# A change to a kernel

A Trainium2 kernel in raw Bass. Each change is traced through the code before it is run; then its result is given, and at the end why.

## The inputs

The reference program's inputs, by name, type and shape:

~~~text
L0_attn_x: float32 [4, 1024, 128]
L0_attn_Wqkv: float32 [128, 384]
L0_attn_Wproj: float32 [128, 128]
L0_ffn_Wg: float32 [128, 512]
L0_ffn_bg: float32 [512]
L0_ffn_Wu: float32 [128, 512]
L0_ffn_bu: float32 [512]
L0_ffn_Wd: float32 [512, 128]
L0_ffn_bd: float32 [128]
L0_ffn_Wq: float32 [128, 512]
L0_ffn_keys: float32 [4, 64, 2, 64]
L0_ffn_down_embed: float32 [512, 128]
L0_ffn_up_embed: float32 [512, 128]
~~~

## The kernel

This version passes the check below. Parts that the changes do not touch are left out, as marked.

~~~python
import numpy as np
import concourse.bass as bass
from concourse import mybir
from contextlib import ExitStack
F32 = mybir.dt.float32
BF16 = mybir.dt.bfloat16
ALU = mybir.AluOpType
ACT = mybir.ActivationFunctionType
AX = mybir.AxisListType
START = 1
B, T, D = 4, 1024, 128
H, DH = 16, 8
F = 512
NEXP, NKEYS, RH, KPH = 512, 64, 4, 8
HALF = D // 2
P = 128
NT = T // P
CHUNK = 512
NC = T // CHUNK
TPC = CHUNK // P
NF = F // P
PAIRS = H // 2
GROUPS = H // 4
XI = NEXP // NKEYS
# ... lines 25 to 30 left out
NCAND = 20
def max_units(c):
    units = []
    for i in range(c * TPC, (c + 1) * TPC):
        for k0 in range(0, P * (i + 1), CHUNK):
            w = min(CHUNK, P * (i + 1) - k0)
            n = max(1, CHUNK // w)
            units += [(i, k0, w, list(range(h + e, h + 2 * n, 2))) for h in range(0, H, 2 * n) for e in range(2)]
    return units
def exp_units(c):
    return [(g, kt, u, max(0, kt - c * TPC) * P)
            for g in range(GROUPS) for kt in range((c + 1) * TPC) for u in range(2)]
def next_tasks():
    tasks = [("xT", c) for c in range(NC)]
# ... lines 45 to 50 left out
def mlp_tasks():
    tasks = [(kind, c, f) for c in range(NC) for kind in ("down", "gate") for f in range(NF)]
    return tasks + [("up", c, f) for c in range(NC) for f in range(NF)]
NEXT = {t: k for k, t in enumerate(next_tasks())}
NNEXT = len(NEXT)
# ... lines 56 to 124 stand in the diff
                if (self.j if is_next(phase, t) else self.i) is not None and not (self.i is None and phase != "M")]
    def batch(self, phase, t):
        return self.j if is_next(phase, t) else self.i
FIRST = Pass(None, 0)
NFIRST = len(FIRST.work)
NWORK = len(Pass(0, 1).work)
ALONE = [("ln",), ("xn", 0), ("xT", 0), ("xn", 1), ("xT", 1)]
for _n in range(NT + 1):
    if _n < NT:
        ALONE.append(("qkv", _n))
    if _n >= 1:
        ALONE += [("split", _n - 1), ("parts", _n - 1)]
# ... lines 137 to 144 stand in the diff
    def begin(self, p):
        if p.i is not None:
            self.first = self.first or self.n
            self.base = self.first + p.i * self.per
        self.n = 0
    def mark(self, ins):
        ins.then_inc(self.sem, 1)
        self.n += 1
        return self.n
    def need(self, n):
        self.engine.wait_ge(self.sem, START + self.base + n)
# ... lines 156 to 158 left out
def build(nc, x, wqkv, wproj, wg, bg, wu, bu, wd, bd, wq, keys, down, up, rope, out):
    ctx = ExitStack()
    with ctx:
        def sb(name, shape, dt=F32):
            return ctx.enter_context(nc.sbuf_tensor(name, shape, dt))
        def sem(name):
            return ctx.enter_context(nc.semaphore(name))
# ... lines 166 to 173 left out
        wproj_sb = sb("wproj_sb", [P, D])
        wg_sb = sb("wg_sb", [P, F])
        wu_sb = sb("wu_sb", [P, F])
        wd_sb = sb("wd_sb", [P, NF, D])
        up_sb = sb("up_sb", [P, NF, D])
# ... lines 179 to 182 left out
        bd_sb = sb("bd_sb", [P, 1])
# ... lines 184 to 197 left out
        xn = sb("xn", [P, NT, D])
# ... lines 199 to 205 left out
        parts = sb("parts", [P, 2, 3, 2 * D], BF16)
# ... lines 207 to 218 left out
        negmaxT = sb("negmaxT", [3 * H, CHUNK], BF16)
# ... lines 220 to 224 left out
        yT = sb("yT", [P, CHUNK])
        sgate = sb("sgate", [P, NC, NF, CHUNK])
        hT = sgate
        sexp = sb("sexp", [P, NC, NF, CHUNK])
        gT = sexp
        sim = sb("sim", [P, 2 * RH, NKEYS])
        simx = sb("simx", [P, RH, XI])
        top = sb("top", [P, 2 * RH, KPH])
        cand = sb("cand", [P, RH, NCAND])
        best = sb("best", [P, RH, KPH])
        ND = RH * (KPH + XI + NKEYS)
        dif = sb("dif", [P, ND])
        edif = sb("edif", [P, ND])
        zsum = sb("zsum", [P, RH])
        zinv = sb("zinv", [P, RH])
        exz = sb("exz", [P, RH, XI])
        ssum = sb("ssum", [P, RH, XI, NKEYS])
        wsum = sb("wsum", [P, RH, XI * NKEYS])
        coef4 = wsum
        inside = sb("inside", [P, RH])
# ... lines 245 to 250 stand in the diff
        work = ctx.enter_context(nc.psum_tensor("work", [P, CHUNK], F32))
        mbank = ctx.enter_context(nc.psum_tensor("mbank", [P, 2, CHUNK], F32))
        sbank = ctx.enter_context(nc.psum_tensor("sbank", [P, 2, 2, CHUNK], F32))
        ybank = ctx.enter_context(nc.psum_tensor("ybank", [P, CHUNK], F32))
# ... lines 255 to 267 left out
        work_filled = sem("work_filled")
        work_copied = sem("work_copied")
# ... lines 270 to 288 left out
        dif_ready = sem("dif_ready")
        edif_ready = sem("edif_ready")
        zinv_ready = sem("zinv_ready")
        pairs_ready = sem("pairs_ready")
        weighed = sem("weighed")
        clipped_ready = sem("clipped_ready")
        kept_ready = sem("kept_ready")
        coef_ready = sem("coef_ready")
# ... lines 297 to 305 left out
        NU = [len(exp_units(c)) for c in range(NC)]
        NM = [len(max_units(c)) for c in range(NC)]
# ... lines 308 to 314 left out
        def copied(e, p, t):
            e.wait_ge(work_copied, START + p.base + p.work[t] + 1)
        def filled_before(e, p, t=None):
            e.wait_ge(work_filled, START + p.base + (p.work[t] + 1 if t else 0))
# ... lines 319 to 323 left out
        def _(sp):
# ... lines 325 to 344 left out
            def run(p, rows, next_rows, out_rows):
# ... lines 346 to 366 left out
                if j is not None:
# ... lines 368 to 380 left out
                    for hh in range(2):
                        r = HALF * hh + KQ
                        sp.dma_start(qs[r:r + 3, :, :], zero_rows[:, :, :].to_broadcast([3, PAIRS, T])).then_inc(parts_loaded, 16)
# ... lines 384 to 393 left out
            sp.wait_ge(out_stored, START + B * NC * 16)
        @block.gpsimd
        def _(pool):
# ... lines 397 to 400 left out
            for m in (ident, identb):
                g.affine_select(out=m[:, :], in_=m[:, :], pattern=[[-1, P]], compare_op=ALU.not_equal, fill=1.0,
                                base=0, channel_multiplier=1).then_inc(consts_made, 1)
            g.affine_select(out=mask_qk[:, :], in_=mask_qk[:, :], pattern=[[-1, P]], compare_op=ALU.is_ge,
                            fill=MASKED, base=0, channel_multiplier=1).then_inc(consts_made, 1)
            g.affine_select(out=mask_kq[:, :], in_=mask_kq[:, :], pattern=[[1, P]], compare_op=ALU.is_ge,
                            fill=MASKED, base=0, channel_multiplier=-1).then_inc(consts_made, 1)
# ... lines 408 to 416 left out
            pool.wait_ge(weights_loaded, 16 * NLOAD)
            pool.wait_ge(consts_made, NCONST)
            for s in (var_ready, rstd_ready, rot_ready, pairs_ready, weighed, coef_ready, pool_steps):
# ... lines 420 to 426 stand in the diff
                    g.tensor_tensor(vareps[:, :], meanvar[:, :, 1], eps[:, :], ALU.add).then_inc(var_ready, 1)
                    pool.wait_ge(var_ready, START + b + 1)
                    g.tensor_tensor(rstd[:, :], vareps[:, :], half_neg[:, :], ALU.pow).then_inc(rstd_ready, 1)
                elif kind == "qkv":
# ... lines 431 to 445 left out
                elif kind == "sim":
                    copied(pool, p, ("sim", n))
                    pool.wait_ge(kept_ready, START + (b * NT + n) * RH)
                    for h in range(RH):
                        g.tensor_tensor(ssum[:, h, :, :],
# ... lines 451 to 457 stand in the diff
                        zinv[:, :].unsqueeze(2).to_broadcast([P, RH, XI]), ALU.mult))
                    steps.need(k)
                    ey = edif[:, RH * (KPH + XI):].rearrange("p (h j) -> p h j", h=RH)
                    for h in range(RH):
                        g.tensor_tensor(wsum[:, h, :].rearrange("p (i j) -> p i j", i=XI),
# ... lines 463 to 469 stand in the diff
                    filled_before(pool, p, ("experts", n // TPC - 1, NF - 1) if n >= TPC else None)
                    c = n % TPC
                    pool.wait_ge(clipped_ready, START + b * NT + n + 1)
                    k = steps.mark(g.tensor_tensor(coef[:, c, :], coef4[:, 0, :], coef4[:, 1, :], ALU.add))
                    steps.need(k)
                    g.tensor_tensor(coef[:, c, NEXP - 1:NEXP], coef[:, c, NEXP - 1:NEXP], clipped[:, :], ALU.add)\
                        .then_inc(coef_ready, 1)
                    pool.wait_ge(coef_ready, START + b * NT + n + 1)
            def run(p):
                steps.begin(p)
# ... lines 480 to 486 stand in the diff
                steps.end(p)
            run(FIRST)
            with pool.Fori(0, B - 1) as i:
# ... lines 490 to 492 left out
        def _(act):
            a = nc.scalar
            for n, dst in enumerate(SETUP):
                act.wait_ge(setup_filled, n + 1)
                a.activation(dst, work[:, 0:dst.shape[-1]], ACT.Copy).then_inc(setup_copied, 1)
            act.wait_ge(weights_loaded, 16 * NLOAD)
            act.wait_ge(consts_made, NCONST)
            for s in (yT4_ready, edif_ready, probs_ready, next_read_scalar, work_copied):
# ... lines 501 to 507 stand in the diff
                    a.activation(negmaxT[:, :], workb[0:3 * H, 0:CHUNK], ACT.Copy).then_inc(work_copied, 1)
                elif kind == "sim":
                    n = t[1]
                    act.wait_ge(dif_ready, START + b * NT + n)
                    act.wait_ge(pairs_ready, START + (b * NT + n) * RH)
                    a.activation(sim[:, :, :], work[:, :].rearrange("p (g k) -> p g k", k=NKEYS), ACT.Copy)\
                        .then_inc(work_copied, 1)
                elif kind == "weights":
                    n = t[1]
                    act.wait_ge(dif_ready, START + b * NT + n + 1)
                    act.wait_ge(weighed, START + (b * NT + n) * RH)
                    a.activation(edif[:, :], dif[:, :], ACT.Exp).then_inc(edif_ready, 1)
                elif kind == "ycopy":
                    k = t[1] * GROUPS + t[2]
                    act.wait_ge(probs_used, START + b * PRODS + (sum(NU[:t[1]]) + (t[2] + 1) * NU[t[1]] // GROUPS) // 2)
                    filled_before(act, p, ("y", (k - 1) // GROUPS, (k - 1) % GROUPS) if k else None)
# ... lines 524 to 535 stand in the diff
                    a.activation(sexp[:, c, f, :], src, ACT.Silu).then_inc(next_read_scalar, 1)
                else:
                    a.activation(sgate[:, c, f, :], src, ACT.Silu, bias=bg_sb[:, f:f + 1])\
                        .then_inc(next_read_scalar, 1)
            def exponentials(p, c, n):
                gr, kt, u, q0 = exp_units(c)[n]
                k = sum(NU[:c]) + n
                act.wait_ge(scores_filled, START + p.i * UNITS + k + 1)
                act.wait_ge(probs_used, START + p.i * PRODS + max(k // 2 + 1 - NPT // 2, 0))
# ... lines 545 to 560 stand in the diff
            run(LAST)
        @block.vector
        def _(dve):
            v = nc.vector
            TOP_STEPS = 1 + 2 * RH + 4 + 2 + RH + 2
            steps = Steps(dve, dve_steps, NT + 3 * NT + (1 + 3) + (2 + 3) + NT * TOP_STEPS + NC * GROUPS)
            dve.wait_ge(weights_loaded, 16 * NLOAD)
# ... lines 568 to 624 stand in the diff
                    dve.wait_ge(x_loaded, START + 16 * (b + 1))
                    for n in range(NT):
                        k = steps.mark(v.bn_stats(stats[:, n, :], xin[:, n, :]))
# ... lines 628 to 631 left out
                elif kind == "xn":
# ... lines 633 to 635 left out
                    for m in range(n * TPC, (n + 1) * TPC):
                        v.tensor_scalar(xn[:, m, :], xin[:, m, :], meanvar[:, m, 0:1], rstd[:, m:m + 1],
                                        ALU.subtract, ALU.mult).then_inc(xn_ready, 1)
# ... lines 639 to 652 left out
                elif kind == "split":
# ... lines 654 to 664 left out
                    v.tensor_tensor(pt[:, 2, :], rest[:, :], pt[:, 1, :], ALU.subtract).then_inc(parts_ready, 1)
# ... lines 666 to 672 left out
            def up_product(b, t):
                _, c, f = t
                next_ready(dve, b, t)
                v.scalar_tensor_tensor(out=hT[:, c, f, :], in0=mbank[:, next_bank(t), :], scalar=bu_sb[:, f:f + 1],
                                       in1=sgate[:, c, f, :], op0=ALU.add, op1=ALU.mult)\
                    .then_inc(next_read_vector, 1)
            def task(p, phase, t):
# ... lines 680 to 686 stand in the diff
                        .then_inc(work_copied, 1)
                elif kind == "y":
                    gr = t[2]
                    wv = work[:, :].rearrange("p (n j d) -> p n j d", n=TPC, j=4)
                    k = steps.mark(v.reciprocal(yinv[:, :, :], wv[:, :, :, DH]))
                    steps.need(k)
                    v.tensor_tensor(ytm[:, :, 4 * gr:4 * gr + 4, :], wv[:, :, :, 0:DH],
                                    yinv[:, :, :].unsqueeze(3).to_broadcast([P, TPC, 4, DH]), ALU.mult)\
                        .then_inc(work_copied, 1)
                elif kind == "outT":
                    c = t[1]
                    dve.wait_ge(res_loaded, START + 16 * (b * NC + c + 1))
# ... lines 699 to 710 stand in the diff
                v.tensor_reduce(pmax[:, it, k0 // CHUNK, heads[0]:heads[-1] + 1:2],
                                mbank[:, k % 2, 0:w * len(heads)].rearrange("p (h w) -> p h w", w=w),
                                axis=AX.X, op=ALU.max).then_inc(max_read, 1)
            def negated(p, c):
                dve.wait_ge(max_read, START + p.i * MUNITS + sum(NM[:c + 1]))
                n = slice(c * TPC, (c + 1) * TPC)
                m = pmax[:, n, 0, :]
                if c > 0:
                    k = steps.mark(v.tensor_tensor(mrest[:, :, :], m, pmax[:, n, 1, :], ALU.max))
                    steps.need(k)
                    m = mrest[:, :, :]
                k = steps.mark(v.tensor_scalar(rmax[:, :, :], m, -1.0, None, ALU.mult))
                steps.need(k)
                filled_before(dve, p, ("negmaxT", c - 1) if c else None)
                pj = [ap.rearrange("p n (j e) -> p n e j", e=2) for ap in (rmax[:, :, :], mrest[:, :, :])]
                k = steps.mark(v.tensor_copy(negmax[:, :, :, 0, :], pj[0]))
                steps.need(k)
                k = steps.mark(v.tensor_tensor(pj[1], pj[0], negmax[:, :, :, 0, :], ALU.subtract))
                steps.need(k)
                k = steps.mark(v.tensor_copy(negmax[:, :, :, 1, :], pj[1]))
# ... lines 731 to 755 stand in the diff
                run(loop_pass(i))
            run(LAST)
        @block.tensor
        def _(pe):
            t_ = nc.tensor
# ... lines 761 to 763 left out
            def setup_done(ins):
                nonlocal n
                ins.then_inc(setup_filled, 1)
# ... lines 767 to 770 left out
            for h in range(RH):
                setup_done(t_.transpose(work[:, 0:P], wq_sb[:, h, :, :].rearrange("p a n -> p (a n)"), ident[:, :]))
                setup_done(t_.transpose(work[:, 0:NKEYS], keys_sb[:, h, :, :].rearrange("k a n -> k (a n)"), ident[0:NKEYS, 0:NKEYS]))
                for s in range(2):
                    r = slice(HALF * s, HALF * (s + 1))
                    setup_done(t_.matmul(work[:, 0:NKEYS], wqT[r, :], keysT[r, :], start=True, stop=True))
            for s in (work_filled, max_filled, scores_filled, probs_used, next_filled):
                pe.sem_inc(s, START)
# ... lines 779 to 787 stand in the diff
                    for n in range(TPC):
                        ins = t_.transpose(workb[:, n * P:(n + 1) * P], negmax_pad[:, n, :], identb[:, :])
                elif kind == "sim":
                    n = t[1]
                    if phase == "M":
                        pe.wait_ge(xnT_moved, START + 16 * (b + 1))
                    ins = t_.matmul(work[:, :], xnT[:, n * P:(n + 1) * P],
                                    wsim[:, :, :, :].rearrange("p a h k -> p (a h k)"), start=True, stop=True)
                elif kind == "y":
                    k = t[1] * GROUPS + t[2]
                    pe.wait_ge(yT4_ready, START + b * NC * GROUPS + k + 1)
                    for n in range(TPC):
                        ins = t_.transpose(work[:, n * P:(n + 1) * P], yT4[:, n * P:(n + 1) * P], ident[:, :])
                elif kind == "yT":
                    for n in range(TPC):
                        ins = t_.transpose(work[:, n * P:(n + 1) * P],
                                           ytm[:, n, :, :].rearrange("p h d -> p (h d)"), ident[:, :])
                elif kind == "experts":
                    pe.wait_ge(coef_ready, START + b * NT + (t[1] + 1) * TPC)
# ... lines 807 to 818 stand in the diff
                ins.then_inc(work_filled, 1)
            def ahead(b, t):
# ... lines 821 to 824 left out
                else:
                    before = [u for u in NEXT if NEXT[u] == k - 2][0]
                    if READER[before] == "scalar":
                        pe.wait_ge(next_read_scalar, START + b * NREAD["scalar"] + reads(before))
                    else:
                        pe.wait_ge(next_read_vector, START + b * NREAD["vector"] + reads(before))
                if kind == "xT":
                    pe.wait_ge(xn_ready, START + b * NT + (n + 1) * TPC)
                    for m in range(TPC):
                        ins = t_.transpose(bank[:, m * P:(m + 1) * P], xn[:, n * TPC + m, :], ident[:, :])
                elif kind == "qkv":
                    if n % TPC == 0:
                        pe.wait_ge(next_read_vector, START + b * NREAD["vector"] + reads(("xT", n // TPC)))
                    ins = t_.matmul(bank[:, 0:3 * D], xnT_next[:, n * P:(n + 1) * P], wqkv_sb[:, :],
                                    start=True, stop=True)
                elif kind == "parts":
                    pe.wait_ge(parts_ready, START + b * NT + n + 1)
                    for a in range(2):
                        for s in range(3):
                            m = 3 * a + s
                            ins = t_.transpose(mbankb[k % 2][:, m * P:(m + 1) * P],
                                               parts[:, n % 2, s, a * D:(a + 1) * D], identb[:, :])
                else:
                    w = {"down": downT, "gate": wg_sb, "up": wu_sb}[kind]
                    ins = t_.matmul(bank, w[:, n * P:(n + 1) * P], xnT[:, tokens(t[1])], start=True, stop=True)
                ins.then_inc(next_filled, 1)
            def side(p, phase, k):
                for t in p.side(phase, k):
                    if t in NEXT:
                        ahead(p.j, t)
                    else:
                        task(p, phase, t)
            def max_unit(i, k, unit):
                it, k0, w, heads = unit
                if k >= 2:
                    pe.wait_ge(max_read, START + i * MUNITS + k - 1)
                elif k == 0:
                    pe.wait_ge(next_read_vector, START + (i + 1) * NREAD["vector"])
                for s, h in enumerate(heads):
                    r = slice(HALF * (h % 2), HALF * (h % 2) + ROWS)
                    diag = k0 + w == P * (it + 1)
                    ins = t_.matmul(mbank[:, k % 2, s * w:(s + 1) * w], qs[r, h // 2, it * P:(it + 1) * P],
                                    ks[r, h // 2, k0:k0 + w], start=True, stop=not diag)
                    if diag:
                        ins = t_.matmul(mbank[:, k % 2, (s + 1) * w - P:(s + 1) * w], identb[:, :],
                                        mask_qk[:, :], start=False, stop=True)
                ins.then_inc(max_filled, 1)
            def scores(i, c, k, unit):
                gr, kt, u, q0 = unit
                pe.wait_ge(probs_ready, START + i * UNITS + max(k - 1, 0))
                for j in range(2):
                    r = slice(HALF * j, HALF * j + ROWS)
                    diag = kt >= c * TPC
                    ins = t_.matmul(sbank[:, k % 2, j, q0:CHUNK], ks[r, 2 * gr + u, kt * P:(kt + 1) * P],
                                    qs[r, 2 * gr + u, c * CHUNK + q0:(c + 1) * CHUNK],
                                    start=True, stop=not diag)
                    if diag:
                        ins = t_.matmul(sbank[:, k % 2, j, q0:q0 + P], identb[:, :], mask_kq[:, :],
                                        start=False, stop=True)
                ins.then_inc(scores_filled, 1)
            def values(i, c, k, unit):
                gr, kt, _, q0 = unit
                pe.wait_ge(probs_ready, START + i * UNITS + k + 2)
                if kt == 0:
                    pe.wait_ge(yT4_ready, START + i * NC * GROUPS + c * GROUPS + gr)
                last = kt == (c + 1) * TPC - 1
                for j in range(4):
                    v0 = (4 * gr + j) * (DH + 1)
# ... lines 893 to 919 stand in the diff
                        if t in NEXT:
# ... lines 921 to 932 stand in the diff
                    if p.j is not None:
                        ahead(p.j, t)
                    side(p, "M", k)
# ... lines 936 to 958 left out
~~~

## The check

Each version is built for the chip and then run in the instruction-level simulator with its race detector on. The run must end, and the outputs must be finite and agree with the reference within bounds. A version can fail by a data race, a semaphore race, a deadlock, NaN or inf, wrong values, a read of memory that it has not written, or a refusal by the build. The simulator fills memory that was never written with NaN and refuses most reads of bytes that still belong to an earlier tile.

## Change 1, to the kernel above

~~~diff
--- before.py
+++ after.py
@@ -56,69 +56,91 @@
 NMLP = len(mlp_tasks())
 READER = {t: "scalar" if t[0] in ("down", "gate") else "vector" for t in NEXT}
 NREAD = {e: sum(r == e for r in READER.values()) for e in ("scalar", "vector")}
-RETRIEVAL = ("sim", "weights", "zsum", "keep")
+RETRIEVAL = [("sim", 0), ("cand", 1), ("best", 2), ("dif", 3), ("weights", 4), ("zsum", 5.5), ("zinv", 6.5),
+             ("keep", 9), ("inside", 14), ("clip", 15)]
+STAGES = [kind for kind, _ in RETRIEVAL]
 def reads(t):
     return sum(READER[u] == READER[t] for u in NEXT if NEXT[u] <= NEXT[t])
+EARLY = 14
+PHASES = [("B", len(max_units(0)), 0.7), ("E", EARLY, 0.7), ("C", len(exp_units(0)), 2.4), ("G", 8, 1.0),
+          ("D", len(exp_units(1)), 1.25), ("M", NMLP, 1.0)]
 def build_slots():
     slots = {}
+    line, now, begin = [], 0.0, {}
+    for phase, steps, length in PHASES:
+        begin[phase] = now
+        for k in range(steps):
+            line.append((now, phase, k))
+            now += length
+    total = now
     def put(phase, step, *tasks):
         slots.setdefault((phase, step), []).extend(tasks)
-    for n, stages in enumerate(RETRIEVE_AT):
-        for kind, (phase, step) in zip(RETRIEVAL, stages):
-            put(phase, step, (kind, n))
+    def put_at(time, *tasks):
+        time %= total
+        _, phase, k = next((e for e in line if e[0] >= time), line[0])
+        put(phase, k, *tasks)
+    for n, (phase, start, slack) in enumerate(RETRIEVE_AT):
+        for kind, after in RETRIEVAL:
+            at = begin[phase] + start + (after if after < 7 else after + slack)
+            if kind == "keep":
+                for h in range(RH):
+                    put_at(at + 1.2 * h, (kind, n, h))
+            else:
+                put_at(at, (kind, n))
     u = [len(exp_units(c)) for c in range(NC)]
     for e in range(NF):
-        put("C", 6 + e, ("experts", 0, e))
-        put("D", 30 + 3 * e, ("experts", 1, e))
+        put_at(begin["C"] + EXPERTS_AT[0] + 2.4 * e, ("experts", 0, e))
+        put_at(begin["D"] + EXPERTS_AT[1] + 2.5 * e, ("experts", 1, e))
+        for c in range(NC):
+            put("B", 4 + 20 * c + 4 * e, ("hidden", c, e))
     for g in range(GROUPS):
         at = (g + 1) * u[0] // GROUPS + 1
-        put(*(("C", at) if at < u[0] else ("D", 0)), ("ycopy", 0, g))
-        put(*(("C", at + 1) if at < u[0] else ("D", 1)), ("y", 0, g))
+        put(*(("C", at) if at < u[0] else ("G", 0)), ("ycopy", 0, g))
+        put(*(("C", at + 1) if at < u[0] else ("G", 1)), ("y", 0, g))
         at = (g + 1) * u[1] // GROUPS + 1
         put(*(("D", at) if at < u[1] else ("M", 0)), ("ycopy", 1, g))
         put(*(("D", at + 1) if at < u[1] else ("M", 1)), ("y", 1, g))
-    put("D", 3, ("yT", 0))
-    put("D", 5, ("out", 0))
-    put("D", 8, ("outT", 0))
+    put("G", 3, ("yT", 0))
+    for e in range(NF + 1):
+        put("D", 2 + e, ("out", 0, e))
+        put("M", 4 + e // 2, ("out", 1, e))
+    put("D", 9, ("outT", 0))
     put("M", 3, ("yT", 1))
-    put("M", 5, ("out", 1))
-    put("M", 7, ("outT", 1))
-    put("D", 0, ("ln",))
-    put("D", 3, ("xn", 0), ("xT", 0))
-    put("D", 5, ("xn", 1), ("xT", 1))
+    put("M", 8, ("outT", 1))
+    put("G", 0, ("ln",))
+    put("G", 3, ("xn", 0), ("xT", 0))
+    put("G", 5, ("xn", 1), ("xT", 1))
     for n in range(NT + 1):
-        at = 7 + 46 * n // NT
+        at = 3 + 48 * n // NT
         if n < NT:
             put("D", at, ("qkv", n))
         if n >= 1:
             put("D", at + 1, ("split", n - 1))
             put("D", at + 2, ("parts", n - 1))
     return slots
-RETRIEVE_AT = [
-    [("M", 9), ("M", 17), ("M", 18), ("B", 6)],
-    [("B", 7), ("B", 13), ("B", 14), ("B", 22)],
-    [("B", 23), ("B", 29), ("B", 30), ("B", 38)],
-    [("B", 39), ("C", 0), ("C", 1), ("C", 4)],
-    [("C", 5), ("C", 7), ("C", 8), ("C", 12)],
-    [("C", 13), ("C", 15), ("C", 16), ("C", 20)],
-    [("C", 21), ("C", 23), ("C", 24), ("C", 28)],
-    [("D", 1), ("D", 5), ("D", 6), ("D", 12)],
-]
+RETRIEVE_AT = [("M", 15, 0), ("B", 9, 0), ("B", 26, 0), ("E", 8, 0), ("C", 20, 0), ("C", 60, 0), ("D", 6, 4), ("D", 30, 4)]
+EXPERTS_AT = (22, 60)
 SLOTS = build_slots()
-PHASES = [("B", len(max_units(0))), ("C", len(exp_units(0))), ("D", len(exp_units(1))), ("M", NMLP)]
+MAXIMA = {("B", k): [k] for k in range(len(max_units(0)))}
+MAXIMA.update({("E", k): [len(MAXIMA) + k] for k in range(EARLY)})
+_done = len(MAXIMA)
+_left = len(max_units(0)) + len(max_units(1)) - _done
+MAXIMA.update({("C", k): range(_done + _left * k // len(exp_units(0)), _done + _left * (k + 1) // len(exp_units(0)))
+               for k in range(len(exp_units(0)))})
 PREPARE = ("ln", "xn", "xT", "qkv", "split", "parts")
 def is_next(phase, t):
-    return t[0] in PREPARE or phase == "M" and t[0] in RETRIEVAL
+    return t[0] in PREPARE or phase == "M" and t[0] in STAGES
 class Pass:
     def __init__(self, i, j, base=0):
         self.i, self.j = i, j
         self.base = base
         order = []
-        for phase, steps in PHASES:
+        for phase, steps, _ in PHASES:
+            if phase in "EG" and i is not None:
+                order.append(("negmaxT", "EG".index(phase)))
             for k in range(steps):
-                order += [t for t in self.side(phase, k) if t[0] in ("sim", "experts", "y", "yT", "out", "outT")]
-            if phase in "BC" and i is not None:
-                order.append(("negmaxT", "BC".index(phase)))
+                order += [t for t in self.side(phase, k) if t[0] in ("sim", "experts", "y", "yT", "outT")
+                          or t[0] in ("hidden", "out") and t[2] == (NF - 1 if t[0] == "hidden" else NF)]
         self.work = {t: k for k, t in enumerate(order)}
     def side(self, phase, step):
         return [t for t in SLOTS.get((phase, step), [])
@@ -137,8 +159,6 @@
 def loop_pass(i):
     return Pass(i, i + 1, NFIRST + i * NWORK)
 LAST = Pass(B - 1, None, NFIRST + (B - 1) * NWORK)
-def pieces(total, parts, k):
-    return range(total * k // parts, total * (k + 1) // parts)
 class Steps:
     def __init__(self, engine, sem, per_pass):
         self.engine, self.sem, self.per, self.base, self.n, self.first = engine, sem, per_pass, 0, 0, 0
@@ -245,6 +265,7 @@
         inside1 = sb("inside1", [P, 1])
         clipped = sb("clipped", [P, 1])
         coef = sb("coef", [P, TPC, NEXP])
+        hidden_sum = sb("hidden_sum", [P, NC, CHUNK])
         oT = sb("oT", [P, CHUNK])
         xres = sb("xres", [P, TPC, D])
         osb = sb("osb", [P, TPC, D])
@@ -420,7 +441,7 @@
                 pool.sem_inc(s, START)
             steps = Steps(pool, pool_steps, 6 * NT)
             def task(p, phase, t):
-                kind, n, b = t[0], t[-1], p.batch(phase, t)
+                kind, n, b = t[0], t[-1] if len(t) == 2 else 0, p.batch(phase, t)
                 if kind == "ln":
                     pool.wait_ge(stats_done, START + (b + 1) * NT)
                     pool.wait_ge(xn_ready, START + b * NT)
@@ -451,7 +472,7 @@
                                         sim[:, h, 0:XI].unsqueeze(2).to_broadcast([P, XI, NKEYS]),
                                         sim[:, RH + h:RH + h + 1, :].to_broadcast([P, XI, NKEYS]), ALU.add)\
                             .then_inc(pairs_ready, 1)
-                elif kind == "zsum":
+                elif kind == "zinv":
                     pool.wait_ge(zinv_ready, START + b * NT + n + 1)
                     k = steps.mark(g.tensor_tensor(
                         exz[:, :, :], edif[:, RH * KPH:RH * (KPH + XI)].rearrange("p (h i) -> p h i", h=RH),
@@ -463,7 +484,7 @@
                                         exz[:, h, :].unsqueeze(2).to_broadcast([P, XI, NKEYS]),
                                         ey[:, h:h + 1, :].to_broadcast([P, XI, NKEYS]), ALU.mult)\
                             .then_inc(weighed, 1)
-                elif kind == "keep":
+                elif kind == "clip":
                     pool.wait_ge(kept_ready, START + (b * NT + n + 1) * RH)
                     k = steps.mark(g.tensor_tensor(coef4[:, 0:2, :], coef4[:, 0:2, :], coef4[:, 2:4, :], ALU.add))
                     steps.need(k)
@@ -480,7 +501,7 @@
                 if p is FIRST:
                     for t in ALONE:
                         task(p, "D", t)
-                for phase, count in PHASES:
+                for phase, count, _ in PHASES:
                     for k in range(count):
                         for t in p.side(phase, k):
                             task(p, phase, t)
@@ -501,7 +522,7 @@
                 act.sem_inc(s, START)
             def task(p, phase, t):
                 kind, b = t[0], p.batch(phase, t)
-                if kind in ("negmaxT", "sim", "yT", "out"):
+                if kind in ("negmaxT", "sim", "yT") or kind == "hidden" and t in p.work:
                     filled(act, p, t)
                 if kind == "negmaxT":
                     act.wait_ge(negmax_stored, START + (b * NC + t[1]) * 16)
@@ -524,12 +545,14 @@
                     a.activation(yT4[:, :], ybank[:, :], ACT.Copy).then_inc(yT4_ready, 1)
                 elif kind == "yT":
                     a.activation(yT[:, :], work[:, :], ACT.Copy).then_inc(work_copied, 1)
-                elif kind == "out":
-                    a.activation(oT[:, :], work[:, :], ACT.Identity, bias=bd_sb[:, 0:1]).then_inc(work_copied, 1)
+                elif kind == "hidden" and t in p.work:
+                    filled_before(act, p)
+                    a.activation(hidden_sum[:, t[1], :], work[:, :], ACT.Identity, bias=bd_sb[:, 0:1])\
+                        .then_inc(work_copied, 1)
             def silu(p, t):
                 kind, c, f = t
                 if p.i is not None:
-                    filled_before(act, p, ("out", c))
+                    filled_before(act, p, ("out", c, NF))
                 next_ready(act, p.j, t)
                 src = mbank[:, next_bank(t), :]
                 if kind == "down":
@@ -545,16 +568,16 @@
                 a.activation(pT[:, k % NPT, :, q0:CHUNK], sbank[:, k % 2, :, q0:CHUNK], ACT.Exp,
                              scale=SCALE).then_inc(probs_ready, 1)
             def run(p):
-                for phase, count in PHASES:
+                for phase, count, _ in PHASES:
                     for k in range(count):
+                        if k == 0 and phase in "EG" and p.i is not None:
+                            task(p, phase, ("negmaxT", "EG".index(phase)))
                         if phase in "CD" and p.i is not None:
                             exponentials(p, "CD".index(phase), k)
                         if phase == "M" and p.j is not None and READER[mlp_tasks()[k]] == "scalar":
                             silu(p, mlp_tasks()[k])
                         for t in p.side(phase, k):
                             task(p, phase, t)
-                    if phase in "BC" and p.i is not None:
-                        task(p, phase, ("negmaxT", "BC".index(phase)))
             run(FIRST)
             with act.Fori(0, B - 1) as i:
                 run(loop_pass(i))
@@ -568,57 +591,64 @@
             for s in (stats_done, xn_ready, qk_copied, parts_ready, max_read, negmax_ready, dif_ready,
                       zinv_ready, kept_ready, clipped_ready, next_read_vector, dve_steps):
                 dve.sem_inc(s, START)
-            def best_pairs(p, b, n):
-                copied(dve, p, ("sim", n))
-                dve.wait_ge(kept_ready, START + (b * NT + n) * RH)
-                steps.mark(v.tensor_copy(simx[:, :, :], sim[:, 0:RH, 0:XI]))
-                for a in range(2 * RH):
-                    k = steps.mark(v.max(top[:, a, :], sim[:, a, :]))
-                steps.need(k)
+            def choose(p, phase, t):
+                kind, n, b = t[0], t[1], p.batch(phase, t)
                 xs, ys = top[:, 0:RH, :], top[:, RH:2 * RH, :]
                 def wide(ap, w):
                     return ap.to_broadcast([P, RH, w])
-                steps.mark(v.tensor_tensor(cand[:, :, 0:8], ys, wide(xs[:, :, 0:1], 8), ALU.add))
-                steps.mark(v.tensor_tensor(cand[:, :, 8:12], ys[:, :, 0:4], wide(xs[:, :, 1:2], 4), ALU.add))
-                steps.mark(v.tensor_tensor(cand[:, :, 12:16].rearrange("p h (a b) -> p h a b", a=2),
-                                           ys[:, :, 0:2].unsqueeze(2).to_broadcast([P, RH, 2, 2]),
-                                           xs[:, :, 2:4].unsqueeze(3).to_broadcast([P, RH, 2, 2]), ALU.add))
-                k = steps.mark(v.tensor_tensor(cand[:, :, 16:20], xs[:, :, 4:8], wide(ys[:, :, 0:1], 4),
-                                               ALU.add))
-                dve.wait_ge(edif_ready, START + b * NT + n)
-                steps.need(k)
-                o = RH * KPH
-                steps.mark(v.tensor_tensor(dif[:, o:o + RH * XI].rearrange("p (h i) -> p h i", h=RH),
-                                           simx[:, :, :], wide(xs[:, :, 0:1], XI), ALU.subtract))
-                o += RH * XI
-                steps.mark(v.tensor_tensor(dif[:, o:].rearrange("p (h j) -> p h j", h=RH),
-                                           sim[:, RH:2 * RH, :], wide(ys[:, :, 0:1], NKEYS), ALU.subtract))
-                for h in range(RH):
-                    k = steps.mark(v.max(best[:, h, :], cand[:, h, :]))
-                steps.need(k)
-                v.tensor_tensor(dif[:, 0:RH * KPH].rearrange("p (h r) -> p h r", h=RH), best[:, :, :],
-                                wide(best[:, :, 0:1], KPH), ALU.subtract).then_inc(dif_ready, 1)
-            def weight_sums(b, n):
-                dve.wait_ge(edif_ready, START + b * NT + n + 1)
-                k = steps.mark(v.tensor_reduce(zsum[:, :],
+                if kind == "sim":
+                    copied(dve, p, t)
+                    dve.wait_ge(kept_ready, START + (b * NT + n) * RH)
+                    steps.mark(v.tensor_copy(simx[:, :, :], sim[:, 0:RH, 0:XI]))
+                    for a in range(2 * RH):
+                        steps.mark(v.max(top[:, a, :], sim[:, a, :]))
+                elif kind == "cand":
+                    steps.need(steps.n)
+                    steps.mark(v.tensor_tensor(cand[:, :, 0:8], ys, wide(xs[:, :, 0:1], 8), ALU.add))
+                    steps.mark(v.tensor_tensor(cand[:, :, 8:12], ys[:, :, 0:4], wide(xs[:, :, 1:2], 4), ALU.add))
+                    steps.mark(v.tensor_tensor(cand[:, :, 12:16].rearrange("p h (a b) -> p h a b", a=2),
+                                               ys[:, :, 0:2].unsqueeze(2).to_broadcast([P, RH, 2, 2]),
+                                               xs[:, :, 2:4].unsqueeze(3).to_broadcast([P, RH, 2, 2]), ALU.add))
+                    steps.mark(v.tensor_tensor(cand[:, :, 16:20], xs[:, :, 4:8], wide(ys[:, :, 0:1], 4), ALU.add))
+                elif kind == "best":
+                    dve.wait_ge(edif_ready, START + b * NT + n)
+                    steps.need(steps.n)
+                    o = RH * KPH
+                    steps.mark(v.tensor_tensor(dif[:, o:o + RH * XI].rearrange("p (h i) -> p h i", h=RH),
+                                               simx[:, :, :], wide(xs[:, :, 0:1], XI), ALU.subtract))
+                    o += RH * XI
+                    steps.mark(v.tensor_tensor(dif[:, o:].rearrange("p (h j) -> p h j", h=RH),
+                                               sim[:, RH:2 * RH, :], wide(ys[:, :, 0:1], NKEYS), ALU.subtract))
+                    for h in range(RH):
+                        steps.mark(v.max(best[:, h, :], cand[:, h, :]))
+                elif kind == "dif":
+                    steps.need(steps.n)
+                    v.tensor_tensor(dif[:, 0:RH * KPH].rearrange("p (h r) -> p h r", h=RH), best[:, :, :],
+                                    wide(best[:, :, 0:1], KPH), ALU.subtract).then_inc(dif_ready, 1)
+                elif kind == "zsum":
+                    dve.wait_ge(edif_ready, START + b * NT + n + 1)
+                    steps.mark(v.tensor_reduce(zsum[:, :],
                                                edif[:, 0:RH * KPH].rearrange("p (h r) -> p h r", h=RH),
                                                axis=AX.X, op=ALU.add))
-                steps.need(k)
-                dve.wait_ge(weighed, START + (b * NT + n) * RH)
-                v.reciprocal(zinv[:, :], zsum[:, :]).then_inc(zinv_ready, 1)
-            def keep_best(b, n):
-                dve.wait_ge(coef_ready, START + b * NT + n)
-                for h in range(RH):
+                elif kind == "zinv":
+                    steps.need(steps.n)
+                    dve.wait_ge(weighed, START + (b * NT + n) * RH)
+                    v.reciprocal(zinv[:, :], zsum[:, :]).then_inc(zinv_ready, 1)
+                elif kind == "keep":
+                    h = t[2]
+                    dve.wait_ge(coef_ready, START + b * NT + n)
                     dve.wait_ge(weighed, START + (b * NT + n) * RH + h + 1)
                     v.scalar_tensor_tensor(out=coef4[:, h, :], in0=ssum[:, h, :, :].rearrange("p i j -> p (i j)"),
                                            scalar=best[:, h, KPH - 1:KPH], in1=wsum[:, h, :],
                                            op0=ALU.is_ge, op1=ALU.mult, accum_out=inside[:, h:h + 1])\
                         .then_inc(kept_ready, 1)
-                dve.wait_ge(kept_ready, START + (b * NT + n + 1) * RH)
-                k = steps.mark(v.tensor_reduce(inside1[:, :], inside[:, :], axis=AX.X, op=ALU.add))
-                steps.need(k)
-                v.tensor_scalar(clipped[:, :], inside1[:, :], -1.0, float(RH), ALU.mult, ALU.add)\
-                    .then_inc(clipped_ready, 1)
+                elif kind == "inside":
+                    dve.wait_ge(kept_ready, START + (b * NT + n + 1) * RH)
+                    steps.mark(v.tensor_reduce(inside1[:, :], inside[:, :], axis=AX.X, op=ALU.add))
+                elif kind == "clip":
+                    steps.need(steps.n)
+                    v.tensor_scalar(clipped[:, :], inside1[:, :], -1.0, float(RH), ALU.mult, ALU.add)\
+                        .then_inc(clipped_ready, 1)
             def prepare(b, t):
                 kind, n = t[0], t[-1]
                 if kind == "ln":
@@ -680,7 +710,9 @@
                 kind, b = t[0], p.batch(phase, t)
                 if kind in PREPARE:
                     prepare(b, t)
-                if kind in ("experts", "y", "outT"):
+                if kind in STAGES and kind != "weights":
+                    choose(p, phase, t)
+                if kind in ("experts", "y", "outT") or kind == "out" and t in p.work:
                     filled(dve, p, t)
                 if kind == "experts":
                     v.tensor_tensor(gT[:, t[1], t[2], :], work[:, :], sexp[:, t[1], t[2], :], ALU.mult)\
@@ -699,12 +731,8 @@
                     dve.wait_ge(out_stored, START + 16 * (b * NC + c))
                     v.tensor_tensor(osb[:, :, :], work[:, :].rearrange("p (n d) -> p n d", d=D), xres[:, :, :],
                                     ALU.add).then_inc(work_copied, 1)
-                elif kind == "sim":
-                    best_pairs(p, b, t[1])
-                elif kind == "zsum":
-                    weight_sums(b, t[1])
-                elif kind == "keep":
-                    keep_best(b, t[1])
+                elif kind == "out" and t in p.work:
+                    v.tensor_tensor(oT[:, :], work[:, :], hidden_sum[:, t[1], :], ALU.add).then_inc(work_copied, 1)
             def max_unit(i, k, unit):
                 it, k0, w, heads = unit
                 dve.wait_ge(max_filled, START + i * MUNITS + k + 1)
@@ -731,25 +759,27 @@
                 steps.need(k)
                 v.tensor_tensor(negmax[:, :, :, 2, :], pj[1], negmax[:, :, :, 1, :], ALU.subtract)\
                     .then_inc(negmax_ready, 1)
-            later = max_units(1)
+            units = max_units(0) + max_units(1)
             def run(p):
                 steps.begin(p)
                 if p is FIRST:
                     for t in ALONE:
                         task(p, "D", t)
-                for phase, count in PHASES:
+                for phase, count, _ in PHASES:
                     for k in range(count):
-                        if phase == "B" and p.i is not None:
-                            max_unit(p.i, k, max_units(0)[k])
-                        if phase == "C" and p.i is not None:
-                            for m in pieces(NM[1], NU[0], k):
-                                max_unit(p.i, NM[0] + m, later[m])
+                        maxima = []
+                        if p.i is not None:
+                            maxima = list(MAXIMA.get((phase, k), []))
+                            if k == 0 and phase in "EG":
+                                negated(p, "EG".index(phase))
                         if phase == "M" and p.j is not None and READER[mlp_tasks()[k]] == "vector":
                             up_product(p.j, mlp_tasks()[k])
-                        for t in p.side(phase, k):
-                            task(p, phase, t)
-                    if phase in "BC" and p.i is not None:
-                        negated(p, "BC".index(phase))
+                        side = p.side(phase, k)
+                        for m in range(max(len(maxima), len(side))):
+                            if m < len(maxima):
+                                max_unit(p.i, maxima[m], units[maxima[m]])
+                            if m < len(side):
+                                task(p, phase, side[m])
                 steps.end(p)
             run(FIRST)
             with dve.Fori(0, B - 1) as i:
@@ -779,9 +809,24 @@
             def tokens(c):
                 return slice(c * CHUNK, (c + 1) * CHUNK)
             def task(p, phase, t):
+                kind, b = t[0], p.batch(phase, t)
+                if kind in ("hidden", "out"):
+                    c, e = t[1:]
+                    last = NF - 1 if kind == "hidden" else NF
+                    if e == 0:
+                        pe.wait_ge(work_copied, START + p.base + p.work[kind, c, last])
+                    if kind == "hidden":
+                        pair = (wd_sb[:, e, :], hT[:, c, e, :])
+                    elif e == 0:
+                        pair = (wproj_sb[:, :], yT[:, :])
+                    else:
+                        pair = (up_sb[:, e - 1, :], gT[:, c, e - 1, :])
+                    ins = t_.matmul(work[:, :], pair[0], pair[1], start=e == 0, stop=e == last)
+                    if e == last:
+                        ins.then_inc(work_filled, 1)
+                    return
                 if t not in p.work:
                     return
-                kind, b = t[0], p.batch(phase, t)
                 pe.wait_ge(work_copied, START + p.base + p.work[t])
                 if kind == "negmaxT":
                     pe.wait_ge(negmax_ready, START + b * NC + t[1] + 1)
@@ -807,12 +852,6 @@
                     for n in range(TPC):
                         ins = t_.transpose(work[:, n * P:(n + 1) * P], coef[:, n, t[2] * P:(t[2] + 1) * P],
                                            ident[:, :])
-                elif kind == "out":
-                    c = t[1]
-                    t_.matmul(work[:, :], wproj_sb[:, :], yT[:, :], start=True, stop=False)
-                    for f in range(NF):
-                        t_.matmul(work[:, :], wd_sb[:, f, :], hT[:, c, f, :], start=False, stop=False)
-                        ins = t_.matmul(work[:, :], up_sb[:, f, :], gT[:, c, f, :], start=False, stop=f == NF - 1)
                 elif kind == "outT":
                     for n in range(TPC):
                         ins = t_.transpose(work[:, n * P:(n + 1) * P], oT[:, n * P:(n + 1) * P], ident[:, :])
@@ -893,27 +932,27 @@
                     ins = t_.matmul(ybank[32 * j:32 * j + 32, q0:CHUNK], vaug[:, kt, v0:v0 + 32],
                                     pT[:, (k + j // 2) % NPT, j % 2, q0:CHUNK], start=kt == 0, stop=last)
                 ins.then_inc(probs_used, 1)
-            later = max_units(1)
+            units = max_units(0) + max_units(1)
             def attention(p, c):
                 i = p.i
                 pe.wait_ge(negmax_loaded, START + (i * NC + c + 1) * 2 * 16)
                 if c == 0:
                     pe.wait_ge(v_moved, START + 16 * (i + 1))
-                units = exp_units(c)
+                pairs = exp_units(c)
                 base = sum(NU[:c])
-                for n, unit in enumerate(units):
-                    maxima = list(pieces(NM[1], NU[0], n)) if c == 0 else []
+                for n, unit in enumerate(pairs):
+                    maxima = list(MAXIMA.get(("CD"[c], n), []))
                     for m in maxima[:1]:
-                        max_unit(i, NM[0] + m, later[m])
+                        max_unit(i, m, units[m])
                     scores(i, c, base + n, unit)
                     for m in maxima[1:2]:
-                        max_unit(i, NM[0] + m, later[m])
+                        max_unit(i, m, units[m])
                     if n >= 3 and n % 2 == 1:
-                        values(i, c, base + n - 3, units[n - 3])
+                        values(i, c, base + n - 3, pairs[n - 3])
                     for m in maxima[2:]:
-                        max_unit(i, NM[0] + m, later[m])
+                        max_unit(i, m, units[m])
                     side(p, "CD"[c], n)
-                values(i, c, base + NU[c] - 2, units[-2])
+                values(i, c, base + NU[c] - 2, pairs[-2])
             def run(p):
                 if p is FIRST:
                     for t in ALONE:
@@ -921,12 +960,16 @@
                             ahead(p.j, t)
                 else:
                     pe.wait_ge(parts_loaded, START + (p.i + 1) * (NSTACK * 16))
-                    for k, unit in enumerate(max_units(0)):
-                        max_unit(p.i, k, unit)
-                        side(p, "B", k)
-                    for c in range(NC):
-                        task(p, "BC"[c], ("negmaxT", c))
-                        attention(p, c)
+                    for phase, steps, _ in PHASES:
+                        if phase in "EG":
+                            task(p, phase, ("negmaxT", "EG".index(phase)))
+                        if phase in "BEG":
+                            for k in range(steps):
+                                for m in MAXIMA.get((phase, k), []):
+                                    max_unit(p.i, m, units[m])
+                                side(p, phase, k)
+                        if phase in "CD":
+                            attention(p, "CD".index(phase))
                 if p.j is not None:
                     pe.wait_ge(xnT_moved, START + 16 * (p.j + 1))
                 for k, t in enumerate(mlp_tasks()):
~~~

### Trace

1. The diff, hunk by hunk.
 - Tables: RETRIEVAL becomes ten stages with time offsets. PHASES gains E and G. `put_at` turns times into steps. "hidden" and "out" become several tasks each. MAXIMA replaces `pieces`. `Pass.work` counts only the last part of hidden or out.
 - Buffer: `hidden_sum` [P, NC, CHUNK], F32, 4 KiB per partition.
 - GpSimd: "zsum" work moves to "zinv", "keep" work to "clip"; n is 0 for three-part tuples.
 - ScalarE: "out" is replaced by "hidden", from `work` to `hidden_sum`; `silu` waits on ("out", c, NF); negmaxT moves to the start of E and G.
 - VectorE: `best_pairs`, `weight_sums` and `keep_best` are split in `choose`; "out" adds `hidden_sum` to `work`; `negated` moves; maxima are interleaved with side tasks.
 - TensorE: hidden and out are issued one matmul per task into `work`, with one wait at e == 0; maxima follow MAXIMA.

2. Sizes. `max_units(0)`: i=0 gives 4, i=1 gives 8, i=2 gives 16, i=3 gives 16, total 44. `max_units(1)`: 20+24+32+32 = 108. `exp_units`: 32 and 64. NMLP is 24. Phase begins: B 0, E 44*0.7 = 30.8, C 40.6, G 117.4, D 125.4, M 205.4, total 229.4.

3. MAXIMA. B holds 0..43. The E comprehension is evaluated before `update`, so len is 44 and E holds 44..57. `_done` is 58, `_left` is 94, and C runs from 58 to 152 exclusive: k=0 gives 58,59; k=16 gives 105..106; k=31 ends at 151. Each unit occurs once. `negated(p, 0)` at E step 0 waits for `max_read` 44, and the DVE has issued units 0..43 before that. `negated(p, 1)` at G step 0 waits for 152, all issued by the end of C. PE's negmaxT stands at the start of E and G, the same place as in `Pass.work`. Closed.

4. VectorE step count. `TOP_STEPS = 1 + 2 * RH + 4 + 2 + RH + 2` is 21. New marks: simx 1, top 8, cand 4, dif 2, best 4, zsum 1, inside 1: 21. `steps.need(steps.n)` in each later stage waits for every earlier mark, a stronger wait than the old one. Closed.

5. Wrapping of token tile 0. Its start is M+15 = 220.4. "keep" falls at 229.4, the total, so it maps to B step 0 either by modulo or by the fallback `line[0]`. keep h=3 falls at 3.6, B step 6 (4.2). "inside" at 5.0 is B step 8 (5.6), and "clip" at 6.0 is B step 9 (6.3). The order keep, inside, clip holds, all before the next sim. Closed.

6. `hidden_sum` and hT. PE's hidden reads `hT[:, c, e, :]`, written by DVE `up_product` in the previous M. In `max_unit` at k == 0 PE waits `next_read_vector, START + (i + 1) * NREAD["vector"]`, the whole previous pass, before B step 4. `hidden_sum` is written by ACT after `filled(act, p, t)` and read by DVE at out after the later `work_filled`, which PE issues only once `work_copied` covers hidden. Operands are legal: one PSUM input, one SBUF input, fp32. Closed.

7. Does another task use `work` between the first and last hidden matmul? `put("B", 4 + 20 * c + 4 * e, ("hidden", c, e))` gives B 4, 8, 12, 16 for c=0 and 24, 28, 32, 36 for c=1. RETRIEVE_AT[1] is ("B", 9, 0), so ("sim", 1) is put at time 9.0. `next(e for e in line if e[0] >= time)`: step 12 is at 8.4, step 13 at 9.1. The task lands at B step 13, between hidden e=2 and e=3. ("sim", 2) is at 26.0: step 37 is at 25.9, step 38 at 26.6, after step 36.

8. What that does to the counts. In `Pass.work`, order within B takes sim, and hidden only with t[2] == NF - 1. So index 0 is ("sim", 1) at step 13, index 1 is ("hidden", 0, 3) at step 16, index 2 is ("hidden", 1, 3), index 3 is ("sim", 2). No experts, y or outT task is placed in B: experts start at C+22 and D+60, the others are put in G, C, D and M.

9. Trip i=0 on PE. B steps 0..3 issue max units 0..3. At step 4, after unit 4, the task is ("hidden", 0, 0). The line is `pe.wait_ge(work_copied, START + p.base + p.work[kind, c, last])`, which is START + base + 1. At the end of the previous pass `work_copied` can reach START + base. The one further increment must come from the copy of index 0.

10. Who makes that increment? ACT: `a.activation(sim[:, :, :], work[:, :]...)` for ("sim", 1) with `.then_inc(work_copied, 1)`, after `filled(act, p, t)`. That needs `work_filled` from PE's ("sim", 1) matmul. PE issues it at step 13, behind the wait of step 4 in its own instruction stream. No other copy can run: ("hidden", 0, 3) and all later ones also need PE. The cycle is closed: PE waits for ACT's copy, and the copy waits for a PE instruction behind the wait.

11. Could the sim be filtered out of B? `side` keeps a task when its batch is not None; in the loop pass i is set, and "sim" in phase B is not `is_next`. The same list feeds both `order` and the PE run, so the index and the late position stand together. The FIRST pass runs side tasks only in M, so it does not meet this.

12. out in D, for the same pattern. ("out", 0, e) is put at D 2..6. ("sim", 6) is at 125.4+6 = 131.4: D step 4 is 130.4, step 5 is 131.65, so it lands at step 5. `p.work["out", 0, 4]` counts sim 6, while ("out", 0, 0) waits at step 2. This is a second cycle, later in the pass. In M, out 1 runs at 4, 4, 5, 5, 6 with yT at 3, outT at 8 and sim 0 at 15: no intruder.

13. Would values be damaged first? The sim matmul with start=True into the open group's bank would overwrite the sum and clear its bits, as the Trainium skill's PSUM page states, but PE never reaches it, because step 4 blocks first.

14. Weighing. The wait at B step 4 of the first loop pass is unsatisfiable on every schedule and comes before the D cycle. The earlier pass shows no fault in the printed lines. The forecast is a hang, with PE on `work_copied`, and ACT and DVE waiting for fills that never come.

Verdict before the run: it deadlocks (chance of passing: 3 in 100).

### Result

The version deadlocked.

~~~text
DeadlockException: Deadlock detected!
simulate(): machine quiescent with 11 timeline(s) still parked — deadlock:
  Core 0: PE waits for ACT, ACT waits for PE.
  The program has branches, so an instruction said to be still to come may never run.
  Core 0: PE is stuck at I-5294 (Matmult, kernel.py:824): work_copied (Sem112) is 2 and must be >= 3. ACT I-1078 (Activation, kernel.py:534) would add 1, but comes 2 instructions after I-8759, where ACT is stuck; 66 more instructions would add to it.
  Core 0: ACT is stuck at I-8759 (FusedRegOps, just before kernel.py:534): work_filled (Sem111) is 2 and must be >= 3. PE I-5359 (Matmult, kernel.py:839) would add 1, but comes 45 instructions after I-5294, where PE is stuck; 66 more instructions would add to it.
  Core 0: DVE is stuck at I-2614 (TensorReduce, kernel.py:739): max_filled (Sem123) is 6 and must be >= 7. PE I-5249 (Matmult, kernel.py:908) adds 1 on each pass of its loop, and PE is stuck in that loop at I-5294; 303 more instructions would add to it.
  Core 0: PL is stuck at I-393 (TensorTensor, kernel.py:489): kept_ready (Sem138) is 4 and must be >= 5. DVE I-2584 (TensorScalarPtr, kernel.py:641) adds 1 on each pass of its loop, and DVE is stuck in that loop at I-2614; 63 more instructions would add to it.
  Core 0: SP is 
~~~

## Trying a fix

Steps 7 to 10 found this. PE's wait for `work_copied` >= 3 is START 1, base 1 and index 1 of ("hidden", 0, 3); ACT's `work_filled` >= 3 is ("sim", 1), index 0. Step 12 names its twin in D. Both groups need slots that no other `work` task divides.

~~~diff
--- before.py
+++ after.py
@@ -93,5 +93,5 @@
         put_at(begin["D"] + EXPERTS_AT[1] + 2.5 * e, ("experts", 1, e))
         for c in range(NC):
-            put("B", 4 + 20 * c + 4 * e, ("hidden", c, e))
+            put("B", 4 + 20 * c + 2 * e, ("hidden", c, e))
     for g in range(GROUPS):
         at = (g + 1) * u[0] // GROUPS + 1
@@ -103,5 +103,5 @@
     put("G", 3, ("yT", 0))
     for e in range(NF + 1):
-        put("D", 2 + e, ("out", 0, e))
+        put("D", e, ("out", 0, e))
         put("M", 4 + e // 2, ("out", 1, e))
     put("D", 9, ("outT", 0))
~~~

Hidden now takes B 4 to 10 and 24 to 30, clear of the sims at 13 and 38. Out 0 takes D 0 to 4, after yT at G 3 and before sim 6 at D 5; out 1 was already undivided. Counts follow the tables, and no buffer grows. What stays open is a later fault the first hang hid, likeliest in the left-out SP waits, now that sim 7 stands at D 24 or 25. Chance of passing: 77 in 100.

The patched version passed the check.

The run confirms that no `work` task stands inside a hidden or out group any more. It does not test the B and D hunks apart, so the D cycle stays proven by recount only, and the patched version was not run on a chip. The patch cures the fault. It gives up only spacing: hidden parts stand two steps apart instead of four, and out 0 starts two steps earlier. Nothing in `build_slots` guards against a later clash.

## Why change 1 failed

The rule comes from the code: PE takes its wait at a group's first matmul, while `order` gives the group its index by its last part. A task that fills `work` between the two gets a lower index but a later place in PE's stream, so the wait cannot be met. Before the change one "out" task issued all nine matmuls behind one wait, and nothing could come between. A chip would hang too, since the wait cannot be met. The Trainium skill's page on debugging hangs lists unsatisfiable semaphore waits as a cause.

The trace in hindsight. Steps 7 to 10 decided the case, and they hold. `max_filled` at 6 fits START plus units 0..4, so PE stopped at B step 4. Step 12's second cycle in D recounts correctly, with parts at steps 2..6 and ("sim", 6) at 5. It was not run, because B blocks first, and the patched version lacks it. Step 4 overstates one point: `steps.need(steps.n)` stands only in the cand, best, dif, zinv and clip stages, and it is at least as strong as the old wait, equal to it where no other mark comes between. The failing run does not settle the closures in steps 4 to 6; the patched version keeps those lines, apart from the hidden slots, and passes.

To carry over. When one accumulation is split over several schedule slots, list every task that uses the same bank between its first and last slot. Compare the index used in the opening wait with the place where that wait is issued.
